# A change to a kernel

A Trainium2 kernel in raw Bass. Each change is traced through the code before it is run; then its result is given, and at the end why.

## The inputs

From the reference program:

~~~python
kernel_name = 'mk_xattn_ffn_d2_seqx_r4_fc6c06'
~~~

The reference program's inputs, by name, type and shape:

~~~text
x: float32 [128, 128, 256]
ctx_1024: float32 [128, 128, 256]
mask_1x1xSxS2_ik1: int32 [1, 1, 128, 128]
L0_xattn_w_q: float32 [256, 256]
L0_xattn_b_q: float32 [256]
L0_xattn_w_k: float32 [256, 256]
L0_xattn_b_k: float32 [256]
L0_xattn_w_v: float32 [256, 256]
L0_xattn_b_v: float32 [256]
L0_xattn_w_o: float32 [256, 256]
L0_xattn_b_o: float32 [256]
L0_ffn_Wg: float32 [256, 8]
L0_ffn_bg: float32 [8]
L0_ffn_W1: float32 [8, 256, 1024]
L0_ffn_b1: float32 [8, 1024]
L0_ffn_W2: float32 [8, 1024, 256]
L0_ffn_b2: float32 [8, 256]
L1_xattn_Wv: float32 [16, 16]
L1_xattn_Wk: float32 [16, 16]
L1_xattn_Wq: float32 [16, 16]
L1_xattn_Wo: float32 [256, 256]
L1_xattn_bo: float32 [256]
L1_ffn_W_fc: float32 [1024, 256]
L1_ffn_W_proj: float32 [256, 1024]
~~~

## The kernel

This version passes the check below. Parts that the changes do not touch are left out, as marked.

~~~python
from contextlib import ExitStack
import concourse.bass as bass
from concourse import mybir
F32 = mybir.dt.float32
F16 = mybir.dt.float16
BF16 = mybir.dt.bfloat16
I32 = mybir.dt.int32
U32 = mybir.dt.uint32
ALU = mybir.AluOpType
ACT = mybir.ActivationFunctionType
AX = mybir.AxisListType
P = 128
S = 128
D = 256
KB = D // P
HEADS = 16
DK = D // HEADS
PAIR = 2
QB = HEADS // 2
EXP = 8
HID = 1024
HB = HID // P
EPS = 1e-5
LN_X, CTX_X, W_X, QK_X, Y_X, H_X = 10, 6, 8, 6, 6, 6
PARTS = 3
CHUNKS = 4
CH = 4
LOOP = 4
def p2(e):
    return float(2.0 ** e)
class Unit:
    def __init__(self, base, off):
        self.base, self.off = base, off
# ... lines 34 to 40 left out
    def __init__(self, sem, per=1, count=None):
        self.sem, self.per, self.count = sem, per, count
    def wait(self, eng, unit, k=None):
# ... lines 44 to 83 left out
class Bank:
    def __init__(self, users, count):
        self.users, self.count = users, count
        self.at = {u[0]: i for i, u in enumerate(users)}
    def wait(self, eng, name, unit):
        n = self.at[name]
        step = unit.off + self.users[n][1]
        for m in range(n - 1, n - 1 - 8 * len(self.users), -1):
            _, lag, freed, k = self.users[m % len(self.users)]
# ... lines 93 to 97 left out
class Kit:
    def __init__(self, nc, ctx, stage, whole=None):
        self.nc, self.ctx, self.stage, self.whole, self.sems = nc, ctx, stage, whole or self, []
    def sb(self, name, shape, dt):
        return self.ctx.enter_context(self.nc.sbuf_tensor(f"{self.stage}_{name}", shape, dt))
    def ps(self, name):
        return self.ctx.enter_context(self.nc.psum_tensor(f"{self.stage}_{name}", [P, 512], F32))
    def sem(self, name):
        self.whole.sems.append(self.nc.alloc_semaphore(name=f"{self.stage}_{name}"))
        return self.whole.sems[-1]
    def end_phase(self):
        self.nc.clear_and_free_semaphores(self.sems)
        self.nc.all_engine_barrier()
    def sig(self, name, per=1, count=None):
        return Sig(self.sem(name), per, count)
    def dsig(self, name, n=1):
        return DmaSig([self.sem(f"{name}_a"), self.sem(f"{name}_b")], n)
def three_passes(eng, out, l_hi, l_lo, r_hi, r_lo, start, stop):
# ... lines 116 to 244 stand in the diff
        self.st = [k.sb(f"{name}_st{i}", [P, PAIR, 6], F32) for i in range(2)]
        self.mv = [k.sb(f"{name}_mv{i}", [P, PAIR, 2], F32) for i in range(2)]
        self.ve = [k.sb(f"{name}_ve{i}", [P, PAIR], F32) for i in range(2)]
        self.rs = [k.sb(f"{name}_rs{i}", [P, PAIR], F32) for i in range(2)]
        self.xn = [k.sb(f"{name}_xn{i}", [P, PAIR, D], F32) for i in range(2)]
# ... lines 250 to 271 left out
        g.tensor_tensor(self.rs[s][:, :], self.ve[s][:, :], self.c["minus_half"][:, :],
                        ALU.pow).then_inc(self.s_rs.sem, 1)
# ... lines 274 to 290 left out
def v4(t):
    return t.rearrange("p (b n) -> p b n", b=KB)
def attention(nc, k0, c, w, io, n_seq, first, glog_top=None, idx_d=None):
# ... lines 294 to 297 left out
    with ctx:
# ... lines 299 to 307 left out
        qS = four("qS", [P, QB, PAIR * S], F16)
        kS = four("kS", [P, QB, PAIR * S], F16)
        vx = four("vx", [P, PAIR, HEADS, 2 * DK], F32)
# ... lines 311 to 319 left out
        x1 = two("x1", [P, PAIR, D], F32)
        hT = two("hT", [P, 2, KB, PAIR * S], F16)
        gl = two("gl", [P, PAIR, EXP], F32)
        g8 = two("g8", [P, PAIR, EXP], F32)
        i8 = k.sb("i8", [P, EXP], U32)
        qkd = [nc.dram_tensor(f"qk_scratch{int(first)}{i}", (4, D, PAIR * S), F16, kind="Internal").ap() for i in range(2)]
        ring = [k.ps(f"ring{i}") for i in range(3)]
        sb_ = [k.ps(f"score{i}") for i in range(2)]
# ... lines 328 to 334 stand in the diff
        d_q, d_k, d_x1, d_h = k.dsig("d_q"), k.dsig("d_k"), k.dsig("d_x1"), k.dsig("d_h")
        d_stq, d_stk = k.dsig("d_stq", 6), k.dsig("d_stk", 6)
# ... lines 337 to 339 left out
        s_q, s_k, s_v, s_qh, s_ql, s_kh, s_kl, s_ve = (g(n) for n in "s_q s_k s_v s_qh s_ql s_kh s_kl s_vev".split())
        NC = PAIR * CHUNKS
# ... lines 342 to 356 left out
        with nc.Block() as block:
            @block.sync
            def _(sp):
# ... lines 360 to 391 left out
                def stack(u, done, dst, parts):
                    for hh in range(2):
                        for i, part in enumerate(parts):
                            src = part.rearrange("(b h d) n -> h d b n", h=2, d=DK)[hh]
                            at = 64 * hh + DK * i
                            done.inc(sp.dma_start(dst[u.slot4][at:at + DK, :, :], src), u)
                def stack_q(u):
                    d_q.wait(sp, u)
                    s_st.wait(sp, u.back(4))
                    hi, lo = qkd[u.slot][0], qkd[u.slot][1]
                    stack(u, d_stq, qS, (hi, hi, lo))
                def stack_k(u):
                    if first:
                        d_k.wait(sp, u)
                        hi, lo = qkd[u.slot][2], qkd[u.slot][3]
                    else:
                        hi, lo = io["ct"][u.no][0], io["ct"][u.no][1]
                    s_st.wait(sp, u.back(4))
                    stack(u, d_stk, kS, (hi, lo, hi))
                if first:
                    tasks = [(2, store_ct), (0, load), (6, store_x1), (2, store_q), (5, reload_x), (2, store_k),
                             (2, stack_q), (2, stack_k), (6, store_h)]
# ... lines 414 to 420 stand in the diff
                    d_x1.wait(sp, last)
# ... lines 422 to 424 left out
                if first:
                    sp.wait_ge(s_idx, 1)
                    sp.dma_start(idx_d, i8[0:n_seq, 0:2]).then_inc(s_idxd, 16)
                    sp.wait_ge(s_idxd, 16)
# ... lines 429 to 438 stand in the diff
                    s = u.slot
# ... lines 440 to 442 left out
                    part = [m3[s][:, :, 16 * i:16 * i + 16] for i in range(PARTS)]
# ... lines 444 to 468 left out
            def _(pe):
                pe.wait_ge(s_init, N0)
                ident = c["ident"][:, :]
# ... lines 472 to 512 left out
                    project(u, ring[2], lambda u: xT[u.slot], "wq", "bq", c["ones10"]).then_inc(s_q.sem, 1)
# ... lines 514 to 516 left out
                    project(u, ring[0], lambda u: cT[u.slot4], "wk", "bk", c["ones6"]).then_inc(s_k.sem, 1)
# ... lines 518 to 520 left out
                    project_rows(u, ring[2], lambda u: cT[u.slot4], "wv", "bv", c["ones6"]).then_inc(s_v.sem, 1)
# ... lines 522 to 600 left out
                    project_rows(u, ring[1], lambda u: yT[u.slot], "wo", "bo", c["ones6"]).then_inc(s_o.sem, 1)
# ... lines 602 to 628 left out
            def _(act):
# ... lines 630 to 651 left out
                def copy_v(u):
                    s_v.wait(act, u)
                    s_av.wait(act, u.back(4))
                    act.activation(vx[u.slot4][:, :, :, 0:DK],
                                   ring[2][:, :].rearrange("p (a h d) -> p a h d", a=PAIR, d=DK), ACT.Copy,
                                   scale=p2(-CTX_X - W_X)).then_inc(s_ve.sem, 1)
# ... lines 658 to 669 left out
                def copy_y(a):
                    def go(u):
                        s_av.wait(act, u, CHUNKS * (a + 1))
                        s_yt.wait(act, u.back(2), a + 1)
                        act.activation(yE[u.slot][:, a, :], avb[:, :], ACT.Copy).then_inc(s_ye.sem, 1)
                    return go
                def copy_gate(u):
                    s_g.wait(act, u)
                    s_g8.wait(act, u.back(2))
                    act.activation(gl[u.slot][:, :, :], ring[1][:, 0:PAIR * EXP].rearrange("p (a n) -> p a n", a=PAIR),
                                   ACT.Copy, scale=p2(-LN_X - W_X)).then_inc(s_gl.sem, 1)
# ... lines 681 to 684 left out
                for part in range(NC):
                    n = (part + T_FIRST) % NC
                    tasks += [(lag_t(n), expo(n))] + items[part]
# ... lines 688 to 694 stand in the diff
                        for f, ago in freed:
                            f.wait(v, u.back(ago))
                        v.scalar_tensor_tensor(out=slot_of(dst, u)[:, w0 + 1, :, :], in0=v4(src), scalar=scale,
                                               in1=slot_of(dst, u)[:, w0, :, :], op0=ALU.mult,
                                               op1=ALU.subtract).then_inc(done.sem, 1)
                    return go
                lo_x = lo_part(s_xl, ring[1][:, :], xT, 0, s_xh, [(s_q, 2)], 1.0)
                lo_c = lo_part(s_cl, ring[2][:, :], cT, 0, s_ch, [(s_v, 4), (d_ct, 4)], p2(CTX_X))
# ... lines 703 to 748 left out
                def top(u):
# ... lines 750 to 762 left out
                for part in range(NC):
# ... lines 764 to 840 stand in the diff
                                                           skip_runtime_bounds_check_because="VectorE has clamped them")
    return dict(enumerate(values, first))
def experts(nc, k0, c, w, io, n_seq, gate):
    units = n_seq // PAIR
    NC = PAIR * 2 * 2
    with ExitStack() as ctx:
        k = Kit(nc, ctx, f"{k0.stage}_loop", k0.whole)
        two = lambda name, shape, dt: [k.sb(f"{name}{i}", shape, dt) for i in range(2)]
# ... lines 849 to 859 left out
        s_m1, s_ge, s_hi, s_lo, s_m2 = (k.sig(f"m_{n}", NC) for n in "m1 ge hi lo m2".split())
        s_t, s_x2 = k.sig("m_t", 3 * PAIR), k.sig("m_x2", PAIR)
        x1v = io["x1"].rearrange("(u a) s d -> u s a d", a=PAIR)
        x2v = io["x2"].rearrange("(u a) s d -> u s a d", a=PAIR)
        with nc.Block() as block:
            @block.sync
            def _(sp):
                def load(u):
                    s_m1.wait(sp, u.back(2))
                    d_h.inc(sp.dma_start(hT[u.slot][:, :, :, :], io["h"][u.no]), u)
                    s_t.wait(sp, u.back(2))
                    d_x.inc(sp.dma_start(x1[u.slot][:, :, :], x1v[u.no]), u)
                def store(u):
                    s_x2.wait(sp, u)
                    d_o.inc(sp.dma_start(x2v[u.no], x2[u.slot][:, :, :]), u)
                run_steps(sp, [(0, load), (3, store)], units, 3)
                for s in range(2):
                    d_o.wait(sp, Unit(0, units - 2 + s))
# ... lines 878 to 929 left out
            def _(act):
                e_now = {}
                def read(u):
                    e_now.update(read_experts(nc, act, w["idx"], u, 0))
                def gelu(n):
                    a, ex, half = n // 4, n // 2 % 2, n % 2
                    def go(u):
                        s_m1.wait(act, u, n + 1)
                        s_lo.wait(act, u, n + 1 - NH)
                        e = e_now[2 * a + ex]
                        for j in range(4):
                            i = act.activation(hf[n % NH][:, j, :], hb_[n % 4][:, j * S:(j + 1) * S], ACT.Gelu,
                                               bias=w["b1"][:, bass.ds(e * HB + (4 * half + j), 1)],
                                               scale=p2(-LN_X - W_X))
                        i.then_inc(s_ge.sem, 1)
                    return go
                run_steps(act, [(1, read)] + [(1, gelu(n)) for n in range(NC)], units, 3)
            @block.vector
            def _(v):
                def split(n):
# ... lines 950 to 959 left out
                def add(a):
                    def go(u):
# ... lines 962 to 965 left out
                        at = x1[u.slot][:, a, :]
                        for i in range(4):
                            ex, part = i // 2, i % 2
                            to, done = (sums[i][:, a, :], s_t) if i < 3 else (x2[u.slot][:, a, :], s_x2)
                            v.scalar_tensor_tensor(out=to, in0=yb[a][ex][:, part * D:(part + 1) * D],
                                                   scalar=gate[:, bass.ds(u.no * PAIR + a, 1), ex], in1=at,
                                                   op0=ALU.mult, op1=ALU.add).then_inc(done.sem, 1)
                            if i < 3:
                                s_t.wait(v, u, 3 * a + i + 1)
                            at = to
                    return go
                tasks = []
                for n in range(NC):
                    tasks.append((1, split(n)))
                    if n == 2:
                        tasks.append((2, add(1)))
# ... lines 982 to 1056 stand in the diff
    NC = HB // 2
    STEPS, BETA = 5, 0.9
    with ExitStack() as ctx:
        k = Kit(nc, ctx, f"{k0.stage}_loop", k0.whole)
        two = lambda name, shape, dt: [k.sb(f"{name}{i}", shape, dt) for i in range(2)]
        hT = two("sp_h", [P, 2, KB, PAIR * S], F16)
        x3 = two("sp_x3", [P, PAIR, D], F32)
# ... lines 1064 to 1073 left out
        s_m1, s_r, s_q, s_hi, s_lo, s_m2 = (k.sig(f"p_{n}", NC) for n in "m1 r q hi lo m2".split())
# ... lines 1075 to 1078 left out
        with nc.Block() as block:
            @block.sync
            def _(sp):
                def load(u):
                    s_m1.wait(sp, u.back(2))
                    d_h.inc(sp.dma_start(hT[u.slot][:, :, :, :], io["h3"][u.no]), u)
                    s_out.wait(sp, u.back(2))
                    d_x.inc(sp.dma_start(x3[u.slot][:, :, :], x3v[u.no]), u)
                def store(u):
                    s_out.wait(sp, u)
                    d_o.inc(sp.dma_start(outv[u.no], out[u.slot][:, :, :]), u)
                run_steps(sp, [(0, load), (3, store)], units, 3)
                for s in range(2):
                    d_o.wait(sp, Unit(0, units - 2 + s))
# ... lines 1093 to 1130 left out
            def _(act):
                def relu(n):
                    def go(u):
                        s_m1.wait(act, u, n + 1)
                        s_q.wait(act, u.back(1), n + 1)
                        act.activation(r[n][:, :, :], v4(hb_[n][:, :]), ACT.Relu, scale=p2(-LN_X - W_X)).then_inc(s_r.sem, 1)
                    return go
                def square(n):
                    def go(u):
                        s_r.wait(act, u, n + 1)
                        s_m2.wait(act, u.back(1), n + 1)
                        act.activation(fh[n][:, :, :], r[n][:, :, :], ACT.Square, scale=p2(F_X // 2)).then_inc(s_hi.sem, 1)
                    return go
                def copy_y(u):
                    s_m2.wait(act, u)
                    s_out.wait(act, u.back(2))
                    act.activation(y[u.slot][:, :, :], yb[u.slot][:, :].rearrange("p (a n) -> p a n", a=PAIR), ACT.Copy,
                                   scale=p2(-F_X - W_X)).then_inc(s_y.sem, 1)
                tasks = []
                for n in range(NC):
                    tasks += [(1, relu(n)), (1, square(n))]
                    if n == 1:
                        tasks.append((2, copy_y))
                run_steps(act, tasks, units, 3)
            @block.gpsimd
            def _(g):
                def sq(n):
                    def go(u):
                        s_r.wait(g, u, n + 1)
                        s_lo.wait(g, u.back(1), n + 1)
                        g.tensor_tensor(q[n][:, :, :], r[n][:, :, :], r[n][:, :, :], ALU.mult).then_inc(s_q.sem, 1)
                    return go
                run_steps(g, [(1, sq(n)) for n in range(NC)], units, 3)
            @block.vector
            def _(v):
# ... lines 1166 to 1172 left out
                def fire(first_step, last_step):
                    def go(u):
# ... lines 1175 to 1179 left out
                        for n in range(max(first_step, 2), last_step + 1):
                            m = yy if n == 2 else mem[:, :, :]
                            at = 1 + 3 * (n - 2)
                            s_sp.wait(v, u, at)
                            v.scalar_tensor_tensor(out=pot[:, :, :], in0=m, scalar=BETA, in1=yy, op0=ALU.mult,
                                                   op1=ALU.add).then_inc(s_sp.sem, 1)
                            s_sp.wait(v, u, at + 1)
                            v.scalar_tensor_tensor(out=mem[:, :, :], in0=m, scalar=1.0, in1=pot[:, :, :], op0=ALU.is_gt,
                                                   op1=ALU.subtract, reverse1=True).then_inc(s_sp.sem, 1)
                            s_sp.wait(v, u, at + 2)
                            v.scalar_tensor_tensor(out=cnt[:, :, :], in0=mem[:, :, :], scalar=1.0, in1=cnt[:, :, :],
                                                   op0=ALU.is_gt, op1=ALU.add).then_inc(s_sp.sem, 1)
                        if last_step == STEPS:
# ... lines 1193 to 1195 left out
                            v.scalar_tensor_tensor(out=out[u.slot][:, :, :], in0=cnt[:, :, :], scalar=1.0 / STEPS,
                                                   in1=x3[u.slot][:, :, :], op0=ALU.mult, op1=ALU.add).then_inc(s_out.sem, 1)
                    return go
                run_steps(v, [(1, low(0)), (2, fire(1, 2)), (1, low(1)), (2, fire(3, 3)), (1, low(2)), (2, fire(4, 4)),
                              (1, low(3)), (2, fire(5, 5))], units, 3)
# ... lines 1201 to 1207 stand in the diff
            io[name] = nc.dram_tensor(f"{name}_scratch", (n_seq // PAIR, P, 2, KB, PAIR * S), F16, kind="Internal").ap()
        io["ct"] = nc.dram_tensor("ct_scratch", (n_seq // PAIR, 2, D, PAIR * S), F16, kind="Internal").ap()
# ... lines 1210 to 1242 stand in the diff
    from concourse.bass_utils import run_bass_kernel_spmd as _run
    nc = _bacc.Bacc("TRN2", target_bir_lowering=False, num_devices=1)
    arrays, io = {}, {}
    short = {"ctx_1024": "ctx", "mask_1x1xSxS2_ik1": "mask"}
    for name, value in inputs.items():
        a = _np.ascontiguousarray(value)
        if name in _ROWS:
# ... lines 1250 to 1252 left out
        io[key] = nc.dram_tensor(f"in_{key}", a.shape, mybir.dt.from_np(a.dtype), kind="ExternalInput").ap()
    n_seq = io["x"].shape[0]
    io["out"] = nc.dram_tensor("out_x", tuple(io["x"].shape), F32, kind="ExternalOutput").ap()
# ... lines 1256 to 1258 left out
~~~

## The check

Each version is built for the chip and then run in the instruction-level simulator with its race detector on. The run must end, and the outputs must be finite and agree with the reference within bounds. A version can fail by a data race, a semaphore race, a deadlock, NaN or inf, wrong values, a read of memory that it has not written, or a refusal by the build. The simulator fills memory that was never written with NaN and refuses most reads of bytes that still belong to an earlier tile.

## Change 1, to the kernel above

~~~diff
--- before.py
+++ after.py
@@ -116,129 +116,118 @@
     eng.matmul(out, l_hi, r_hi, start=start, stop=False)
     eng.matmul(out, l_hi, r_lo, start=False, stop=False)
     return eng.matmul(out, l_lo, r_hi, start=False, stop=stop)
-def constants(nc, k, io):
-    c = {}
-    c["ident"] = k.sb("ident", [P, P], F32)
-    c["identb"] = k.sb("identb", [P, P], BF16)
+def together(nc, *programs):
+    with nc.Block() as block:
+        for name in ("sync", "tensor", "scalar", "vector", "gpsimd"):
+            def run(eng, parts=[p[name] for p in programs if name in p]):
+                for part in parts:
+                    part(eng)
+            {"sync": block.sync, "tensor": block.tensor, "scalar": block.scalar, "vector": block.vector,
+             "gpsimd": block.gpsimd}[name](run)
+def constants(k):
+    c = {"ident": k.sb("ident", [P, P], F32), "identb": k.sb("identb", [P, P], BF16)}
+    sel1 = k.sb("sel1", [P, HEADS, 1], BF16)
     c["sel"] = k.sb("sel", [P, HEADS, P], BF16)
     c["ones10"] = k.sb("ones10", [2, D], F16)
     c["ones6"] = k.sb("ones6", [2, D], F16)
     c["minus_half"] = k.sb("minus_half", [P, PAIR], F32)
-    s = k.sem("s_const")
-    with nc.Block() as block:
-        @block.gpsimd
-        def _(g):
-            g.memset(c["ident"][:, :], 0.0).then_inc(s, 1)
-            g.memset(c["identb"][:, :], 0.0).then_inc(s, 1)
-            g.memset(c["sel"][:, :, :], 0.0).then_inc(s, 1)
-            g.memset(c["ones10"][:, :], p2(LN_X)).then_inc(s, 1)
-            g.memset(c["ones6"][:, :], p2(CTX_X)).then_inc(s, 1)
-            g.memset(c["minus_half"][:, :], -0.5).then_inc(s, 1)
-            g.wait_ge(s, 6)
-            n = 6
-            for m in ("ident", "identb"):
-                g.affine_select(out=c[m][:, :], in_=c[m][:, :], compare_op=ALU.not_equal, fill=1.0,
-                                base=0, pattern=[[-1, P]], channel_multiplier=1).then_inc(s, 1)
+    s, s_sel = k.sem("s_const"), k.sem("s_sel")
+    zeroed = [c["ident"][:, :], c["identb"][:, :], sel1[:, :, :]]
+    c["s_ident"], c["ident_ready"] = s, len(zeroed) + 1
+    def gpsimd(g):
+        for t in zeroed:
+            g.memset(t, 0.0).then_inc(s, 1)
+        g.wait_ge(s, len(zeroed))
+        for m in ("ident", "identb"):
+            g.affine_select(out=c[m][:, :], in_=c[m][:, :], compare_op=ALU.not_equal, fill=1.0, base=0,
+                            pattern=[[-1, P]], channel_multiplier=1).then_inc(s, 1)
+        n = 0
+        for g0 in (0, 64):
+            for part in range(PARTS):
+                g.affine_select(out=sel1[:, :, 0], in_=sel1[:, :, 0], compare_op=ALU.not_equal, fill=1.0,
+                                base=-(g0 + 16 * part), pattern=[[-1, HEADS]], channel_multiplier=1).then_inc(s_sel, 1)
                 n += 1
-            for g0 in (0, 64):
-                for part in range(PARTS):
-                    g.affine_select(out=c["sel"][:, :, :], in_=c["sel"][:, :, :],
-                                    compare_op=ALU.not_equal, fill=1.0, base=-(g0 + 16 * part),
-                                    pattern=[[-1, HEADS], [0, P]], channel_multiplier=1).then_inc(s, 1)
-                    n += 1
-                    g.wait_ge(s, n)
-    return c
-def prepare_weights(nc, k, c, mats, rows):
+                g.wait_ge(s_sel, n)
+        g.memset(c["ones10"][:, :], p2(LN_X))
+        g.memset(c["ones6"][:, :], p2(CTX_X))
+        g.memset(c["minus_half"][:, :], -0.5)
+    def vector(v):
+        v.wait_ge(s_sel, 2 * PARTS)
+        v.tensor_copy(c["sel"][:, :, :], sel1[:, :, :].to_broadcast([P, HEADS, P]))
+    return c, {"gpsimd": gpsimd, "vector": vector}
+def weight_buffers(k, mats, rows):
     out = {}
-    jobs = []
     for name, w, tr in mats:
-        n_out, n_in = (w.shape[0], w.shape[1]) if tr else (w.shape[1], w.shape[0])
-        hi = k.sb(f"{name}_hi", [P, n_in // P, n_out], F16)
-        lo = k.sb(f"{name}_lo", [P, n_in // P, n_out], F16)
-        out[name] = (hi, lo)
+        n_out, n_in = w.shape if tr else w.shape[::-1]
+        out[name] = tuple(k.sb(f"{name}_{x}", [P, n_in // P, n_out], F16) for x in ("hi", "lo"))
     for name, b in rows:
-        out[name] = k.sb(f"{name}_rows", [2, b.shape[-1]], F16)
-    with ExitStack() as tmp:
-        kk = Kit(nc, tmp, f"{k.stage}_tmp", k.whole)
-        bank = [kk.ps(f"prep_ps{i}") for i in range(2)]
-        work = []
-        loads = []
-        for name, w, tr in mats:
-            hi, lo = out[name]
-            r, cc = w.shape
-            raw = kk.sb(f"{name}_raw", [P, r // P, cc], F32) if r >= P else None
-            loads.append((raw, w))
-            if tr:
-                for ib in range(cc // P):
-                    for ob in range(0, r // P, 4):
-                        nb = min(4, r // P - ob)
-                        work.append(("t", raw, ib, ob, nb, hi[:, ib, ob * P:(ob + nb) * P],
-                                     lo[:, ib, ob * P:(ob + nb) * P], len(loads)))
-            else:
-                for ib in range(r // P):
-                    work.append(("c", raw, ib, 0, 0, hi[:, ib, :], lo[:, ib, :], len(loads)))
-        rrow = {}
+        out[name] = k.sb(f"{name}_rows", [2, b.shape[0] * b.shape[1]], F16)
+    return out
+def prepare_weights(kk, c, out, mats, rows):
+    loads, turned, plain, biases, parts_of = [], [], [], [], {}
+    bank = [kk.ps(f"prep_ps{i}") for i in range(2)]
+    for name, w, tr in mats:
+        r, n = w.shape
+        hi, lo = out[name]
+        raw = kk.sb(f"{name}_raw", [P, r // P, n], F32)
+        loads.append((raw[:, :, :], w.rearrange("(b p) n -> p b n", p=P)))
+        if tr:
+            for ib in range(n // P):
+                for ob in range(0, r // P, 4):
+                    nb = min(4, r // P - ob)
+                    at = slice(ob * P, (ob + nb) * P)
+                    turned.append(([raw[:, ob + j, ib * P:(ib + 1) * P] for j in range(nb)], hi[:, ib, at],
+                                   lo[:, ib, at], len(loads)))
+        else:
+            plain.append((raw[:, :, :], hi[:, :, :], lo[:, :, :], len(loads)))
+    for name, b in rows:
+        r, n = b.shape
+        raw, parts = kk.sb(f"{name}_rawrow", [r, n], F32), kk.sb(f"{name}_parts", [r, 2, n], F16)
+        loads.append((raw[:, :], b))
+        biases.append((raw[:, :], parts[:, 0, :], parts[:, 1, :], len(loads)))
+        parts_of[name] = parts
+    s_ld, s_t, s_hi, s_lo, s_row = (kk.sem(f"prep_{x}") for x in ("ld", "t", "hi", "lo", "row"))
+    def jobs():
+        for n, (blocks, hi, lo, ld) in enumerate(turned):
+            yield bank[n % 2][:, 0:len(blocks) * P], hi, lo, ld, n + 1
+        for src, hi, lo, ld in plain + biases:
+            yield src, hi, lo, ld, 0
+    count = len(turned) + len(plain) + len(biases)
+    def sync(sp):
+        for to, src in loads:
+            sp.dma_start(to, src).then_inc(s_ld, 16)
+    def place_rows(g):
+        g.wait_ge(s_lo, count)
+        moves = 0
         for name, b in rows:
-            n = b.shape[-1]
-            raw = kk.sb(f"{name}_rawrow", [1, n], F32)
-            parts = kk.sb(f"{name}_parts", [1, 2, n], F16)
-            rrow[name] = (raw, parts, out[name])
-            loads.append((raw, b))
-        s_ld, s_t, s_hi, s_lo, s_row = (kk.sem(f"prep_{x}") for x in ("ld", "t", "hi", "lo", "row"))
-        tw = [w for w in work if w[0] == "t"]
-        with nc.Block() as block:
-            @block.sync
-            def _(sp):
-                for raw, w in loads:
-                    if raw.shape[0] == 1:
-                        sp.dma_start(raw[:, :], w).then_inc(s_ld, 16)
-                    else:
-                        sp.dma_start(raw[:, :, :], w.rearrange("(b p) n -> p b n", p=P)).then_inc(s_ld, 16)
-                sp.wait_ge(s_lo, len(work) + len(rows))
-                for name, b in rows:
-                    raw, parts, dst = rrow[name]
-                    for i in range(2):
-                        sp.dma_start(dst[i:i + 1, :], parts[:, i, :]).then_inc(s_row, 16)
-                sp.wait_ge(s_row, 32 * len(rows))
-            @block.tensor
-            def _(pe):
-                pe.wait_ge(s_ld, 16 * len(loads))
-                for n, (_, raw, ib, ob, nb, hi, lo, _l) in enumerate(tw):
-                    if n >= 2:
-                        pe.wait_ge(s_lo, n - 1)
-                    for j in range(nb):
-                        m = pe.transpose(bank[n % 2][:, j * P:(j + 1) * P],
-                                         raw[:, ob + j, ib * P:(ib + 1) * P], c["ident"][:, :])
-                    m.then_inc(s_t, 1)
-            ordered = tw + [w for w in work if w[0] == "c"]
-            @block.scalar
-            def _(act):
-                act.wait_ge(s_ld, 16 * len(loads))
-                for n, (kind, raw, ib, ob, nb, hi, lo, _l) in enumerate(ordered):
-                    if kind == "t":
-                        act.wait_ge(s_t, n + 1)
-                        src = bank[n % 2][:, 0:nb * P]
-                    else:
-                        src = raw[:, ib, :]
-                    act.activation(hi, src, ACT.Copy, scale=p2(W_X)).then_inc(s_hi, 1)
-                for name, b in rows:
-                    raw, parts, dst = rrow[name]
-                    act.activation(parts[:, 0, :], raw[:, :], ACT.Copy, scale=p2(W_X)).then_inc(s_hi, 1)
-            @block.vector
-            def _(v):
-                v.wait_ge(s_ld, 16 * len(loads))
-                for n, (kind, raw, ib, ob, nb, hi, lo, _l) in enumerate(ordered):
-                    v.wait_ge(s_hi, n + 1)
-                    src = bank[n % 2][:, 0:nb * P] if kind == "t" else raw[:, ib, :]
-                    v.scalar_tensor_tensor(out=lo, in0=src, scalar=p2(W_X), in1=hi, op0=ALU.mult,
-                                           op1=ALU.subtract).then_inc(s_lo, 1)
-                for n, (name, b) in enumerate(rows):
-                    raw, parts, dst = rrow[name]
-                    v.wait_ge(s_hi, len(ordered) + n + 1)
-                    v.scalar_tensor_tensor(out=parts[:, 1, :], in0=raw[:, :], scalar=p2(W_X),
-                                           in1=parts[:, 0, :], op0=ALU.mult,
-                                           op1=ALU.subtract).then_inc(s_lo, 1)
-    return out
+            r, n = b.shape
+            for i in range(2):
+                for j in range(r):
+                    g.dma_start(out[name][i:i + 1, j * n:(j + 1) * n], parts_of[name][j:j + 1, i, :]).then_inc(s_row, 16)
+                    moves += 1
+        g.wait_ge(s_row, 16 * moves)
+    def tensor(pe):
+        pe.wait_ge(c["s_ident"], c["ident_ready"])
+        for n, (blocks, hi, lo, ld) in enumerate(turned):
+            pe.wait_ge(s_ld, 16 * len(loads))
+            if n >= 2:
+                pe.wait_ge(s_lo, n - 1)
+            for j, x in enumerate(blocks):
+                m = pe.transpose(bank[n % 2][:, j * P:(j + 1) * P], x, c["ident"][:, :])
+            m.then_inc(s_t, 1)
+    def scalar(act):
+        act.wait_ge(s_ld, 16 * len(loads))
+        for src, hi, lo, ld, t in jobs():
+            if t:
+                act.wait_ge(s_t, t)
+            act.activation(hi, src, ACT.Copy, scale=p2(W_X)).then_inc(s_hi, 1)
+    def vector(v):
+        v.wait_ge(s_ld, 16 * len(loads))
+        for n, (src, hi, lo, ld, t) in enumerate(jobs()):
+            v.wait_ge(s_hi, n + 1)
+            v.scalar_tensor_tensor(out=lo, in0=src, scalar=p2(W_X), in1=hi, op0=ALU.mult,
+                                   op1=ALU.subtract).then_inc(s_lo, 1)
+    return {"sync": sync, "tensor": tensor, "scalar": scalar, "vector": vector}, {"gpsimd": place_rows}
 class Norm:
     def __init__(self, k, name, c, ticks_v, ticks_g):
         self.c, self.ticks_v, self.ticks_g = c, ticks_v, ticks_g
@@ -328,7 +317,7 @@
         tb = [k.ps(f"scoreT{i}") for i in range(2)]
         avb = k.ps("av")
         tag = "a" if first else "b"
-        s_init, N0 = k.sem("s_init"), 14
+        s_init, N0 = k.sem("s_init"), 6
         ticks_v, ticks_g, ticks_s = (k.sem(f"ticks_{e}") for e in "vgs")
         ln0, ln1 = (Norm(k, f"{n}{tag}", c, ticks_v, ticks_g) for n in ("ln0", "ln1"))
         d_x, d_c, d_xr = k.dsig("d_x"), k.dsig("d_c"), k.dsig("d_xr")
@@ -414,7 +403,6 @@
                 else:
                     tasks = [(2, stack_k), (0, load), (6, store_x1), (2, store_q), (5, reload_x), (2, stack_q),
                              (6, store_h)]
-                sp.wait_ge(s_init, N0)
                 run_steps(sp, tasks, units, DEPTH)
                 for s in range(2):
                     last = Unit(0, units - 2 + s)
@@ -429,10 +417,6 @@
             @block.gpsimd
             def _(p):
                 for t in m3:
-                    p.memset(t[:, :, :], 0.0).then_inc(s_init, 1)
-                for t in vx:
-                    p.memset(t[:, :, :, :], 1.0).then_inc(s_init, 1)
-                for t in qS + kS:
                     p.memset(t[:, :, :], 0.0).then_inc(s_init, 1)
                 p.wait_ge(s_init, N0)
                 def maxima(u):
@@ -688,7 +672,8 @@
                 run_steps(act, tasks, units, DEPTH)
             @block.vector
             def _(v):
-                v.wait_ge(s_init, N0)
+                for t in vx:
+                    v.memset(t[:, :, :, DK:2 * DK], 1.0).then_inc(s_init, 1)
                 def lo_part(done, src, dst, w0, after, freed, scale):
                     def go(u):
                         after.wait(v, u)
@@ -764,77 +749,69 @@
                     tasks += items[part] + [(3, row_max(part))]
                 tasks += [(6, top)] * first
                 run_steps(v, tasks, units, DEPTH)
-def gates(nc, k, top, gate, n_seq):
-    with ExitStack() as tmp:
-        kk = Kit(nc, tmp, f"{k.stage}_tmp", k.whole)
-        e = kk.sb("gate_e", [P, n_seq], F32)
-        d = kk.sb("gate_d", [P, n_seq], F32)
-        s = kk.sem("s_gate")
-        with nc.Block() as block:
-            @block.vector
-            def _(v):
-                v.tensor_tensor(d[:, :], top[:, :, 1], top[:, :, 0], ALU.subtract).then_inc(s, 1)
-                v.wait_ge(s, 2)
-                v.tensor_scalar(d[:, :], e[:, :], 1.0, None, ALU.add).then_inc(s, 1)
-                v.wait_ge(s, 3)
-                v.reciprocal(d[:, :], d[:, :]).then_inc(s, 1)
-                v.wait_ge(s, 4)
-                v.tensor_scalar(gate[:, :, 0], d[:, :], p2(-H_X - W_X), None, ALU.mult).then_inc(s, 1)
-                v.wait_ge(s, 5)
-                v.tensor_tensor(gate[:, :, 1], gate[:, :, 0], e[:, :], ALU.mult).then_inc(s, 1)
-            @block.scalar
-            def _(act):
-                act.wait_ge(s, 1)
-                act.activation(e[:, :], d[:, :], ACT.Exp).then_inc(s, 1)
-def prepare_experts(nc, k, c, io, idx_d, n_seq):
-    w = {"w1_hi": k.sb("w1_hi", [P, EXP, KB, HID], F16), "w1_lo": k.sb("w1_lo", [P, EXP, KB, HID], F16),
-         "w2": k.sb("w2", [P, EXP, HB, 2, D], F16),
-         "b1": k.sb("b1T", [P, EXP * HB], F32), "idx": k.sb("idx", [1, 2 * n_seq], U32)}
+def gates(kk, top, gate, n_seq):
+    e, d = kk.sb("gate_e", [P, n_seq], F32), kk.sb("gate_d", [P, n_seq], F32)
+    s = kk.sem("s_gate")
+    def vector(v):
+        v.tensor_tensor(d[:, :], top[:, :, 1], top[:, :, 0], ALU.subtract).then_inc(s, 1)
+        v.wait_ge(s, 2)
+        v.tensor_scalar(d[:, :], e[:, :], 1.0, None, ALU.add).then_inc(s, 1)
+        v.wait_ge(s, 3)
+        v.reciprocal(d[:, :], d[:, :]).then_inc(s, 1)
+        v.wait_ge(s, 4)
+        v.tensor_scalar(gate[:, :, 0], d[:, :], p2(-H_X - W_X), None, ALU.mult).then_inc(s, 1)
+        v.wait_ge(s, 5)
+        v.tensor_tensor(gate[:, :, 1], gate[:, :, 0], e[:, :], ALU.mult)
+    def scalar(act):
+        act.wait_ge(s, 1)
+        act.activation(e[:, :], d[:, :], ACT.Exp).then_inc(s, 1)
+    return {"vector": vector, "scalar": scalar}
+def expert_buffers(k, n_seq):
+    return {"w1_hi": k.sb("w1_hi", [P, EXP, KB, HID], F16), "w1_lo": k.sb("w1_lo", [P, EXP, KB, HID], F16),
+            "w2": k.sb("w2", [P, EXP, HB, 2, D], F16),
+            "b1": k.sb("b1T", [P, EXP * HB], F32), "idx": k.sb("idx", [1, 2 * n_seq], U32)}
+def prepare_experts(kk, c, w, io, idx_d):
+    SLOTS, HALVES = 4, 2
     jobs = []
     for e in range(EXP):
-        jobs.append((io["L0_ffn_W1"][e].rearrange("(b p) n -> p b n", p=P), "w1", e))
-        jobs.append((io["L0_ffn_W2"][e].rearrange("(b p) n -> p b n", p=P), "w2", e))
-    N = len(jobs)
-    with ExitStack() as tmp:
-        kk = Kit(nc, tmp, f"{k.stage}_expert", k.whole)
-        raw = [kk.sb(f"expert_raw{i}", [P, KB * HID], F32) for i in range(3)]
-        b1r = kk.sb("b1_raw", [EXP * HB, P], F32)
-        bank = kk.ps("b1_ps")
-        s_ld = [kk.sem(f"expert_ld{i}") for i in range(3)]
-        s_hi, s_lo, s_b, s_t, s_i = (kk.sem(f"expert_{x}") for x in ("hi", "lo", "b", "t", "i"))
-        def part(name, e, i):
-            return w["w2"][:, e, :, i, :] if name == "w2" else w["w1_lo" if i else "w1_hi"][:, e, :, :]
-        def view(i, name):
-            return raw[i % 3][:, :].rearrange("p (b n) -> p b n", b=KB if name == "w1" else HB)
-        with nc.Block() as block:
-            @block.sync
-            def _(sp):
-                sp.dma_start(b1r[:, :], io["L0_ffn_b1"].rearrange("e (b p) -> (e b) p", p=P)).then_inc(s_b, 16)
-                sp.dma_start(w["idx"][:, :], idx_d.rearrange("(o t) n -> o (t n)", o=1)).then_inc(s_i, 16)
-                for i, (src, name, e) in enumerate(jobs):
-                    if i >= 3:
-                        sp.wait_ge(s_lo, i - 2)
-                    sp.dma_start(view(i, name), src).then_inc(s_ld[i % 3], 16)
-            @block.tensor
-            def _(pe):
-                pe.wait_ge(s_b, 16)
-                pe.transpose(bank[:, 0:EXP * HB], b1r[:, :], c["ident"][0:EXP * HB, 0:EXP * HB]).then_inc(s_t, 1)
-            @block.scalar
-            def _(act):
-                for i, (src, name, e) in enumerate(jobs):
-                    act.wait_ge(s_ld[i % 3], 16 * (i // 3 + 1))
-                    act.activation(part(name, e, 0), view(i, name), ACT.Copy, scale=p2(W_X)).then_inc(s_hi, 1)
-            @block.vector
-            def _(v):
-                v.wait_ge(s_t, 1)
-                v.tensor_copy(w["b1"][:, :], bank[:, 0:EXP * HB])
-                v.wait_ge(s_i, 16)
-                v.tensor_scalar(w["idx"][:, :], w["idx"][:, :], EXP - 1, None, ALU.min)
-                for i, (src, name, e) in enumerate(jobs):
-                    v.wait_ge(s_hi, i + 1)
-                    v.scalar_tensor_tensor(out=part(name, e, 1), in0=view(i, name), scalar=p2(W_X),
-                                           in1=part(name, e, 0), op0=ALU.mult, op1=ALU.subtract).then_inc(s_lo, 1)
-    return w
+        for i in range(HALVES):
+            at = slice(i * KB // HALVES, (i + 1) * KB // HALVES)
+            jobs.append((io["L0_ffn_W1"][e].rearrange("(b p) n -> p b n", p=P)[:, at, :],
+                         w["w1_hi"][:, e, at, :], w["w1_lo"][:, e, at, :]))
+            at = slice(i * HB // HALVES, (i + 1) * HB // HALVES)
+            jobs.append((io["L0_ffn_W2"][e].rearrange("(b p) n -> p b n", p=P)[:, at, :],
+                         w["w2"][:, e, at, 0, :], w["w2"][:, e, at, 1, :]))
+    raw = [kk.sb(f"expert_raw{i}", [P, KB * HID // HALVES], F32) for i in range(SLOTS)]
+    b1r = kk.sb("b1_raw", [EXP * HB, P], F32)
+    bank = kk.ps("b1_ps")
+    s_ld = [kk.sem(f"expert_ld{i}") for i in range(SLOTS)]
+    s_hi, s_lo, s_b, s_t, s_i = (kk.sem(f"expert_{x}") for x in ("hi", "lo", "b", "t", "i"))
+    def view(i):
+        return raw[i % SLOTS][:, :].rearrange("p (b n) -> p b n", b=jobs[i][1].shape[1])
+    def sync(sp):
+        sp.dma_start(b1r[:, :], io["L0_ffn_b1"].rearrange("e (b p) -> (e b) p", p=P)).then_inc(s_b, 16)
+        sp.dma_start(w["idx"][:, :], idx_d.rearrange("(o t) n -> o (t n)", o=1)).then_inc(s_i, 16)
+        for i, (src, hi, lo) in enumerate(jobs):
+            if i >= SLOTS:
+                sp.wait_ge(s_lo, i - SLOTS + 1)
+            sp.dma_start(view(i), src).then_inc(s_ld[i % SLOTS], 16)
+    def tensor(pe):
+        pe.wait_ge(s_b, 16)
+        pe.transpose(bank[:, 0:EXP * HB], b1r[:, :], c["ident"][0:EXP * HB, 0:EXP * HB]).then_inc(s_t, 1)
+    def scalar(act):
+        for i, (src, hi, lo) in enumerate(jobs):
+            act.wait_ge(s_ld[i % SLOTS], 16 * (i // SLOTS + 1))
+            act.activation(hi, view(i), ACT.Copy, scale=p2(W_X)).then_inc(s_hi, 1)
+    def vector(v):
+        v.wait_ge(s_t, 1)
+        v.tensor_copy(w["b1"][:, :], bank[:, 0:EXP * HB])
+        v.wait_ge(s_i, 16)
+        v.tensor_scalar(w["idx"][:, :], w["idx"][:, :], EXP - 1, None, ALU.min)
+        for i, (src, hi, lo) in enumerate(jobs):
+            v.wait_ge(s_hi, i + 1)
+            v.scalar_tensor_tensor(out=lo, in0=view(i), scalar=p2(W_X), in1=hi, op0=ALU.mult,
+                                   op1=ALU.subtract).then_inc(s_lo, 1)
+    return {"sync": sync, "tensor": tensor, "scalar": scalar, "vector": vector}
 def read_experts(nc, eng, idx, u, first):
     at = idx[0:1, bass.ds(u.no * (2 * PAIR) + first, 2 * PAIR - first)]
     _, values = nc.values_load_multi_w_load_instructions(at, engines=[eng.engine], min_val=0, max_val=EXP - 1,
@@ -982,75 +959,66 @@
                     if n == NC - 1:
                         tasks.append((1, add(0)))
                 run_steps(v, tasks, units, 3)
-def prepare_shared_heads(nc, k, c, io, w):
-    for name, n in (("wa", P), ("wo", D)):
-        nb = 1 if name == "wa" else KB
-        w[name] = (k.sb(f"{name}2_hi", [P, nb, n], F16), k.sb(f"{name}2_lo", [P, nb, n], F16))
-    w["mask"] = k.sb("mask4", [P, CH * S], BF16)
-    w["maskT"] = k.sb("maskT4", [P, CH * S], BF16)
+def shared_head_buffers(k):
+    return {"wa": (k.sb("wa_hi", [P, 1, P], F16), k.sb("wa_lo", [P, 1, P], F16)),
+            "wo": (k.sb("wo2_hi", [P, KB, D], F16), k.sb("wo2_lo", [P, KB, D], F16)),
+            "mask": k.sb("mask4", [P, CH * S], BF16), "maskT": k.sb("maskT4", [P, CH * S], BF16)}
+def prepare_shared_heads(kk, c, w, io):
     masked = -1e20 * p2(2 * QK_X)
-    with ExitStack() as tmp:
-        kk = Kit(nc, tmp, f"{k.stage}_shared", k.whole)
-        bd = [kk.sb(f"bd{i}", [P, P], F32) for i in range(3)]
-        wo = kk.sb("wo_raw2", [P, KB, D], F32)
-        woT = kk.sb("woT2", [P, KB, D], F32)
-        mi = kk.sb("mask_int", [P, S], I32)
-        mf = kk.sb("mask_f", [P, S], F32)
-        b1, b2, b3, b4 = (kk.ps(f"sh_ps{i}") for i in range(4))
-        s_z, s_ld, s_mk, s_pe, s_v, s_a = (kk.sem(f"sh_{x}") for x in ("z", "ld", "mk", "pe", "v", "a"))
-        with nc.Block() as block:
-            @block.gpsimd
-            def _(g):
-                for t in bd:
-                    g.memset(t[:, :], 0.0).then_inc(s_z, 1)
-            @block.sync
-            def _(sp):
-                sp.dma_start(mi[:, :], io["mask"].rearrange("a b s n -> (a b s) n")).then_inc(s_mk, 16)
-                sp.wait_ge(s_z, 3)
-                for t, name in zip(bd, ("Wq", "Wk", "Wv")):
-                    for h in range(P // DK):
-                        at = slice(h * DK, (h + 1) * DK)
-                        sp.dma_start(t[at, at], io[f"L1_xattn_{name}"]).then_inc(s_ld, 16)
-                sp.dma_start(wo[:, :, :], io["L1_xattn_Wo"].rearrange("(b p) n -> p b n", p=P)).then_inc(s_ld, 16)
-            @block.tensor
-            def _(pe):
-                pe.wait_ge(s_ld, 16 * (3 * (P // DK) + 1))
-                pe.matmul(b1[:, 0:P], bd[0][:, :], bd[1][:, :], start=True, stop=True).then_inc(s_pe, 1)
-                for ib in range(KB):
-                    for ob in range(KB):
-                        m = pe.transpose(b2[:, ib * D + ob * P:ib * D + (ob + 1) * P], wo[:, ob, ib * P:(ib + 1) * P],
-                                         c["ident"][:, :])
-                m.then_inc(s_pe, 1)
-                pe.wait_ge(s_v, 1)
-                for ib in range(KB):
-                    m = pe.matmul(b3[:, ib * D:(ib + 1) * D], bd[2][:, :], woT[:, ib, :], start=True, stop=True)
-                m.then_inc(s_pe, 1)
-                pe.wait_ge(s_v, 6)
-                pe.transpose(b4[:, 0:S // 2].bitcast(BF16), w["mask"][:, 0:S], c["identb"][:, :]).then_inc(s_pe, 1)
-            @block.scalar
-            def _(act):
-                act.wait_ge(s_pe, 1)
-                act.activation(w["wa"][0][:, 0, :], b1[:, 0:P], ACT.Copy, scale=p2(W_X)).then_inc(s_a, 1)
-                act.wait_ge(s_pe, 3)
-                act.activation(w["wo"][0][:, :, :], v4(b3[:, :]), ACT.Copy, scale=p2(W_X)).then_inc(s_a, 1)
-            @block.vector
-            def _(v):
-                v.wait_ge(s_pe, 2)
-                v.tensor_copy(woT[:, :, :], v4(b2[:, :])).then_inc(s_v, 1)
-                v.wait_ge(s_mk, 16)
-                v.tensor_scalar(mf[:, :], mi[:, :], 0.0, masked, ALU.is_equal, ALU.mult).then_inc(s_v, 1)
-                v.wait_ge(s_v, 2)
-                for j in range(CH):
-                    v.tensor_copy(w["mask"][:, j * S:(j + 1) * S], mf[:, :]).then_inc(s_v, 1)
-                v.wait_ge(s_a, 1)
-                v.scalar_tensor_tensor(out=w["wa"][1][:, 0, :], in0=b1[:, 0:P], scalar=p2(W_X), in1=w["wa"][0][:, 0, :],
-                                       op0=ALU.mult, op1=ALU.subtract)
-                v.wait_ge(s_a, 2)
-                v.scalar_tensor_tensor(out=w["wo"][1][:, :, :], in0=v4(b3[:, :]), scalar=p2(W_X),
-                                       in1=w["wo"][0][:, :, :], op0=ALU.mult, op1=ALU.subtract)
-                v.wait_ge(s_pe, 4)
-                for j in range(CH):
-                    v.tensor_copy(w["maskT"][:, j * S:(j + 1) * S], b4[:, 0:S // 2].bitcast(BF16))
+    bd = [kk.sb(f"bd{i}", [P, P], F32) for i in range(3)]
+    wo = kk.sb("wo_raw2", [P, KB, D], F32)
+    woT = kk.sb("woT2", [P, KB, D], F32)
+    mi = kk.sb("mask_int", [P, S], I32)
+    mf = kk.sb("mask_f", [P, S], F32)
+    b1, b2, b3, b4 = (kk.ps(f"sh_ps{i}") for i in range(4))
+    s_z, s_ld, s_mk, s_pe, s_v, s_a = (kk.sem(f"sh_{x}") for x in ("z", "ld", "mk", "pe", "v", "a"))
+    def gpsimd(g):
+        for t in bd:
+            g.memset(t[:, :], 0.0).then_inc(s_z, 1)
+        g.dma_start(mi[:, :], io["mask"].rearrange("a b s n -> (a b s) n")).then_inc(s_mk, 16)
+        g.dma_start(wo[:, :, :], io["L1_xattn_Wo"].rearrange("(b p) n -> p b n", p=P)).then_inc(s_ld, 16)
+        g.wait_ge(s_z, 3)
+        for t, name in zip(bd, ("Wq", "Wk", "Wv")):
+            for h in range(P // DK):
+                at = slice(h * DK, (h + 1) * DK)
+                g.dma_start(t[at, at], io[f"L1_xattn_{name}"]).then_inc(s_ld, 16)
+    def tensor(pe):
+        pe.wait_ge(s_ld, 16 * (3 * (P // DK) + 1))
+        pe.matmul(b1[:, 0:P], bd[0][:, :], bd[1][:, :], start=True, stop=True).then_inc(s_pe, 1)
+        for ib in range(KB):
+            for ob in range(KB):
+                m = pe.transpose(b2[:, ib * D + ob * P:ib * D + (ob + 1) * P], wo[:, ob, ib * P:(ib + 1) * P],
+                                 c["ident"][:, :])
+        m.then_inc(s_pe, 1)
+        pe.wait_ge(s_v, 1)
+        for ib in range(KB):
+            m = pe.matmul(b3[:, ib * D:(ib + 1) * D], bd[2][:, :], woT[:, ib, :], start=True, stop=True)
+        m.then_inc(s_pe, 1)
+        pe.wait_ge(s_v, 6)
+        pe.transpose(b4[:, 0:S // 2].bitcast(BF16), w["mask"][:, 0:S], c["identb"][:, :]).then_inc(s_pe, 1)
+    def scalar(act):
+        act.wait_ge(s_pe, 1)
+        act.activation(w["wa"][0][:, 0, :], b1[:, 0:P], ACT.Copy, scale=p2(W_X)).then_inc(s_a, 1)
+        act.wait_ge(s_pe, 3)
+        act.activation(w["wo"][0][:, :, :], v4(b3[:, :]), ACT.Copy, scale=p2(W_X)).then_inc(s_a, 1)
+    def vector(v):
+        v.wait_ge(s_pe, 2)
+        v.tensor_copy(woT[:, :, :], v4(b2[:, :])).then_inc(s_v, 1)
+        v.wait_ge(s_mk, 16)
+        v.tensor_scalar(mf[:, :], mi[:, :], 0.0, masked, ALU.is_equal, ALU.mult).then_inc(s_v, 1)
+        v.wait_ge(s_v, 2)
+        for j in range(CH):
+            v.tensor_copy(w["mask"][:, j * S:(j + 1) * S], mf[:, :]).then_inc(s_v, 1)
+        v.wait_ge(s_a, 1)
+        v.scalar_tensor_tensor(out=w["wa"][1][:, 0, :], in0=b1[:, 0:P], scalar=p2(W_X), in1=w["wa"][0][:, 0, :],
+                               op0=ALU.mult, op1=ALU.subtract)
+        v.wait_ge(s_a, 2)
+        v.scalar_tensor_tensor(out=w["wo"][1][:, :, :], in0=v4(b3[:, :]), scalar=p2(W_X),
+                               in1=w["wo"][0][:, :, :], op0=ALU.mult, op1=ALU.subtract)
+        v.wait_ge(s_pe, 4)
+        for j in range(CH):
+            v.tensor_copy(w["maskT"][:, j * S:(j + 1) * S], b4[:, 0:S // 2].bitcast(BF16))
+    return {"tensor": tensor, "scalar": scalar, "vector": vector, "gpsimd": gpsimd}
 F_X = 4
 def spiking(nc, k0, c, w, io, n_seq):
     units = n_seq // PAIR
@@ -1201,7 +1169,6 @@
 def build(nc, io, n_seq=128):
     with ExitStack() as ctx:
         k = Kit(nc, ctx, "all")
-        c = constants(nc, k, io)
         for name in ("x1", "x2", "x3"):
             io[name] = nc.dram_tensor(f"{name}_scratch", (n_seq, S, D), F32, kind="Internal").ap()
         for name in ("h", "h3"):
@@ -1210,33 +1177,41 @@
         idx_d = nc.dram_tensor("idx_scratch", (n_seq, 2), U32, kind="Internal").ap()
         top = k.sb("top", [P, n_seq, 2], F32)
         gate = k.sb("gate", [P, n_seq, 2], F32)
+        c, make_constants = constants(k)
+        late_mats = [("wf", io["L1_ffn_W_fc"], True), ("wp", io["L1_ffn_W_proj"], True)]
+        late_rows = [("bo", io["L1_xattn_bo"]), ("b2", io["L0_ffn_b2"])]
+        w_late = weight_buffers(k, late_mats, late_rows)
+        w_late.update(shared_head_buffers(k))
         with ExitStack() as c1:
             k1 = Kit(nc, c1, "phase1")
-            w = prepare_weights(nc, k1, c, [("wq", io["L0_xattn_w_q"], True), ("wk", io["L0_xattn_w_k"], True),
-                                            ("wv", io["L0_xattn_w_v"], True), ("wo", io["L0_xattn_w_o"], True),
-                                            ("wg", io["L0_ffn_Wg"], False)],
-                                [("bq", io["L0_xattn_b_q"]), ("bk", io["L0_xattn_b_k"]), ("bv", io["L0_xattn_b_v"]),
-                                 ("bo", io["L0_xattn_b_o"]), ("bg", io["L0_ffn_bg"])])
+            mats = [("wq", io["L0_xattn_w_q"], True), ("wk", io["L0_xattn_w_k"], True), ("wv", io["L0_xattn_w_v"], True),
+                    ("wo", io["L0_xattn_w_o"], True), ("wg", io["L0_ffn_Wg"], False)]
+            biases = [("bq", io["L0_xattn_b_q"]), ("bk", io["L0_xattn_b_k"]), ("bv", io["L0_xattn_b_v"]),
+                      ("bo", io["L0_xattn_b_o"]), ("bg", io["L0_ffn_bg"])]
+            w = weight_buffers(k1, mats, biases)
+            with ExitStack() as tmp:
+                together(nc, *prepare_weights(Kit(nc, tmp, "prep1", k1), c, w, mats, biases), make_constants)
             attention(nc, k1, c, w, io, n_seq, True, top, idx_d)
             k1.end_phase()
-        gates(nc, k, top, gate, n_seq)
         with ExitStack() as c2:
             k2 = Kit(nc, c2, "phase2")
-            w = prepare_weights(nc, k2, c, [], [("b2", io["L0_ffn_b2"])])
-            w.update(prepare_experts(nc, k2, c, io, idx_d, n_seq))
+            w = expert_buffers(k2, n_seq)
+            w["b2"] = w_late["b2"]
+            with ExitStack() as tmp:
+                kk = Kit(nc, tmp, "prep2", k2)
+                split, rows = prepare_weights(kk, c, w_late, late_mats, late_rows)
+                together(nc, gates(kk, top, gate, n_seq), split, prepare_shared_heads(kk, c, w_late, io),
+                         prepare_experts(kk, c, w, io, idx_d), rows)
             experts(nc, k2, c, w, io, n_seq, gate)
             k2.end_phase()
         with ExitStack() as c3:
             k3 = Kit(nc, c3, "phase3")
-            w = prepare_weights(nc, k3, c, [], [("bo", io["L1_xattn_bo"])])
-            prepare_shared_heads(nc, k3, c, io, w)
-            attention(nc, k3, c, w, io, n_seq, False)
+            attention(nc, k3, c, w_late, io, n_seq, False)
             k3.end_phase()
         with ExitStack() as c4:
             k4 = Kit(nc, c4, "phase4")
-            w = prepare_weights(nc, k4, c, [("wf", io["L1_ffn_W_fc"], True), ("wp", io["L1_ffn_W_proj"], True)], [])
-            spiking(nc, k4, c, w, io, n_seq)
-_ROWS = ("L0_xattn_b_q", "L0_xattn_b_k", "L0_xattn_b_v", "L0_xattn_b_o", "L0_ffn_bg", "L1_xattn_bo", "L0_ffn_b2")
+            spiking(nc, k4, c, w_late, io, n_seq)
+_ROWS = ("L0_xattn_b_q", "L0_xattn_b_k", "L0_xattn_b_v", "L0_xattn_b_o", "L0_ffn_bg", "L1_xattn_bo")
 def kernel(**inputs):
     import numpy as _np
     import concourse.bacc as _bacc
~~~

### Trace

1. The diff in order.
- `together` is new. It opens one Block and runs, per engine, the parts of all programs in argument order.
- `constants` now returns programs. It adds `sel1`, `s_sel` and `c["ident_ready"]`, and builds `sel` by a vector broadcast copy.
- `weight_buffers` and `prepare_weights` are split. The latter returns two dicts, the second being `{"gpsimd": place_rows}`. Its DMAs of rows move from sync to gpsimd.
- In attention, `N0` goes 14 to 6, sync's wait on `s_init` goes, the gpsimd memsets of `vx`, `qS`, `kS` go, and vector memsets the upper half of `vx`.
- `gates`, `prepare_experts` (4 half-size slots) and `prepare_shared_heads` become programs. The mask and weight loads of `prepare_shared_heads` move to gpsimd.
- `build` groups them: phase 1 is prep plus constants, phase 2 is everything else. Late weights live in `k`. `_ROWS` loses `L0_ffn_b2`.

2. Does `s_init` still reach its constant? The old 14 was `m3` plus three `four` lists, so 2 + 4 + 4 + 4. Now gpsimd gives 2 and vector gives 4, total 6 = `N0`. The tensor engine's `pe.wait_ge(s_init, N0)` is met. Scalar's `copy_v` writes columns `0:DK` and the new memset writes `DK:2 * DK`, which are disjoint. It also waits on `s_v`, whose producer sits behind that `s_init` wait.

3. Who writes `qS` and `kS` now? `stack` writes at `64 * hh + DK * i` for i = 0..2, that is partitions 0 to 47 and 64 to 111. Partitions 48 to 63 and 112 to 127 now have no writer. Whether the score matmuls read 48 or 64 rows is in the left-out lines of the tensor program, so this stays an open risk and not a finding.

4. Semaphores of the constants. `zeroed` has 3 entries, so `s` reaches 3 after the memsets and 4 after the `ident` select. `c["ident_ready"]` is 3 + 1 = 4. In the counting, 4 can be met only by an affine_select. The first one is `ident`; `identb` follows on the same queue. `s_sel` goes 1 to 6, and vector waits for `2 * PARTS` = 6. The values agree.

5. Order inside the phase 1 Block. The call is `together(nc, *prepare_weights(Kit(nc, tmp, "prep1", k1), c, w, mats, biases), make_constants)`. The programs are therefore split, `{"gpsimd": place_rows}`, constants. `parts=[p[name] for p in programs if name in p]` keeps that order:
- sync: the loads;
- tensor: the transposes;
- scalar: the hi parts;
- vector: the lo parts, then the `sel` copy;
- gpsimd: `place_rows`, then the constants' `gpsimd`.

Is there anything gpsimd must do before `place_rows` can finish?

6. Run it with numbers. `mats` has wq, wk, wv, wo, each transposed. With 256 x 256 weights each gives ib = 0, 1 and one ob with nb = 2, so `turned` has 8 entries. `plain` has 1 (wg) and `biases` 5, so `count` is 14.
- gpsimd's first instruction is `g.wait_ge(s_lo, count)`, a wait for 14, with `s_lo` at 0.
- sync issues 10 loads without waiting, and `s_ld` reaches 160.
- tensor's first instruction is `pe.wait_ge(c["s_ident"], c["ident_ready"])`, a wait for 4 on `s_const`. Only `g.memset(t, 0.0).then_inc(s, 1)` and the two `affine_select` calls increment it. They stand behind gpsimd's wait.
- scalar passes `s_ld` at 160, then its first job has t = 1, so `act.wait_ge(s_t, 1)`. `s_t` is raised only by tensor's `m.then_inc(s_t, 1)`, behind the wait for 4.
- vector passes `s_ld`, then waits for `s_hi` 1, which only scalar raises.
- `s_lo` thus stays 0 and gpsimd stays at its first wait.

The cycle is gpsimd on vector, vector on scalar, scalar on tensor, tensor on gpsimd.

7. Could anything break that cycle? Could the constants have been issued earlier? `c, make_constants = constants(k)` only allocates and defines closures; it emits no instruction. `s_const` begins at 0 and no other program touches it. The Trainium skill's overview states that each engine has its own instruction stream with its own program counter, so a wait at the head of the Pool stream holds what follows it. Does the first tensor wait apply even with transposes? `turned` is not empty, and the wait stands before the loop in any case. The cycle holds on every schedule.

8. Does the build refuse first on space? Phase 2 preparation is the fullest visible point. Bytes per partition:
- `k`: top and gate 2048, ident 512, identb 256, sel1 32, sel 4096, ones 1024, minus_half 8, together 7976.
- late: wf 8192, wp 8192, bo rows 512, b2 rows 4096, wa 512, wo 2048, masks 2048, together 25600.
- experts: w1 65536, w2 65536, b1 256, idx 1024, together 132352.
- temporaries: gates 1024, wf and wp raw 16384, row raws and parts 4096, shared 6656, expert raw and b1 raw 16896, together 45056.

The sum is 210984, against about 208 KiB usable (the Trainium skill's SBUF page). It fits by about 1,800. PSUM takes 2 + 4 + 1 = 7 banks of 8. Attention's full total cannot be formed, since its buffers are partly left out.

9. The remaining places, briefly. In phase 2 the order is gates, split, shared heads, experts, `rows`. gpsimd runs the shared heads' DMAs first, waiting only on its own `s_z`, then `place_rows`. `ident` would be ready already, so that Block has no such cycle. Vector there does gates first, whose `s` 2 comes from scalar's first part, so those meet. Expert loads wait for `s_lo` at `i - SLOTS + 1`: i = 4 waits for 1 and i = 31 waits for 28, both reachable in order. `b2` has 8 rows of 256, placed at `j * n`, filling 2048 columns of a `[2, 2048]` tile.

10. Operands. `affine_select` with `sel1[:, :, 0]` and pattern `[[-1, HEADS]]` is 2-D on both sides. The `to_broadcast` source is `[P, HEADS, 1]` in SBUF, and VectorE reads it legally. No GpSimd instruction touches PSUM in the new parts. Nothing here is seen to stop the build.

11. Weighing. The cycle of step 6 is certain and is met in the first Block of the program, before attention or any output. The unwritten partitions of step 3 and the tight space of step 8 are possible only; the first would come later, and only the second could pre-empt it at build. The forecast is a deadlock: gpsimd waits in `place_rows` for `s_lo` 14 while tensor waits for an identity that gpsimd has yet to write.

Verdict before the run: it deadlocks (chance of passing: 3 in 100).

### Result

The version deadlocked.

~~~text
DeadlockException: Deadlock detected!
simulate(): machine quiescent with 29 timeline(s) still parked — deadlock:
  core 0 I-124: parked on SemWait { wait: SyncWait { sync_type: semaphore, id: 104, ant_name: Some("prep1_prep_hi"), wait_mode: sem_ge_imm, wait_value: Some(1), wait_reg: None }, receive_overhead_ns: 7 }
[cut]
~~~

## Trying a fix

Steps 5 and 6 found it. I-124, parked on `prep1_prep_hi` for 1, is the vector program's first `s_hi` wait; `place_rows` ahead of `make_constants` closes the cycle. A repair can issue the constants' gpsimd part first; the argument order does that without touching any wait.

~~~diff
--- before.py
+++ after.py
@@ -1191,5 +1191,5 @@
             w = weight_buffers(k1, mats, biases)
             with ExitStack() as tmp:
-                together(nc, *prepare_weights(Kit(nc, tmp, "prep1", k1), c, w, mats, biases), make_constants)
+                together(nc, make_constants, *prepare_weights(Kit(nc, tmp, "prep1", k1), c, w, mats, biases))
             attention(nc, k1, c, w, io, n_seq, True, top, idx_d)
             k1.end_phase()
~~~

gpsimd now raises `s_const` to 4 before `place_rows` waits for 14, so tensor, scalar and vector can proceed. Vector first waits for `s_sel` 6, which gpsimd raises without needing any other engine, so no new cycle appears. Counts and space stay as they were. The remaining risks are the unwritten partitions of `qS` and `kS`, if left-out matmuls read them, and a race in attention or phase 2 that the deadlock hid. Chance of passing: 80 in 100.

The patched version passed the check.

The run confirms that placing `make_constants` first removes the deadlock; the patched version was not run on a chip. The patch cures the fault and keeps every part of the change. It also orders more than the ring requires: vector's low parts now stand behind its wait for `s_sel` 6 and the copy into `sel`. Only the order on gpsimd closed the ring, so placing only the `place_rows` program after `make_constants` would, by the code, also open it. The printed code shows no other place to mend, since phase 2 already puts `rows` last.

## Why change 1 failed

The deciding rule is that each engine has one instruction stream in program order. The code's loop over parts fixes the order, and the Trainium skill's overview gives the separate streams.

Before the change, `constants` had a Block of its own ahead of `prepare_weights`, and the row DMAs waited on sync, so no such ring existed.

A chip would hang too, by the code; not run.

The trace in hindsight. The forecast was right, by the real cause. Step 6 decided it, with the order from step 5. Recounted: 10 loads give 160, 8 + 1 + 5 = 14, and the phase 2 sum is 210984 with about 1,800 bytes left.

Step 3 rested on left-out tensor lines. The patched version keeps the removed `qS` and `kS` memsets out and passes, so in the simulator that doubt is closed. The space doubt of step 8 is closed as well, since the failing version was built and simulated. The 256 x 256 shapes in step 6 are those of the input list; the ring needs only one entry in `turned`, so that scalar waits for `s_t`.

To carry over. When separate Blocks are merged into one per-engine list of parts, follow each wait to its producer, and from there to the waits that stand ahead of the producer on its own engine, including those of other parts. A chain of such steps that comes back to its start is a deadlock; a producer behind another part's wait is harmless where that wait can be met without it, as in phase 2.
